# A change to a kernel

A Trainium2 kernel in raw Bass. Each change is traced through the code before it is run; then its result is given, and at the end why.

## The inputs

From the reference program:

~~~python
kernel_name = 'mk_sandwich_d1_jaxref_r4_d31c33'
~~~

The reference program's inputs, by name, type and shape:

~~~text
L0_attn_x: float32 [1, 2048, 1024]
L0_attn_Wq: float32 [1024, 1024]
L0_attn_Wkv: float32 [1024, 512]
L0_attn_Wo: float32 [1024, 1024]
L0_attn_bo: float32 [1024]
L0_ffn_gate_Wq: int32 [2752, 512]
L0_ffn_up_Wq: int32 [2752, 512]
L0_ffn_down_Wq: int32 [1024, 1376]
L0_ffn_gate_scale: float32 [2752, 16]
L0_ffn_gate_zero: float32 [2752, 16]
L0_ffn_up_scale: float32 [2752, 16]
L0_ffn_up_zero: float32 [2752, 16]
L0_ffn_down_scale: float32 [1024, 43]
L0_ffn_down_zero: float32 [1024, 43]
~~~

## The kernel

This version passes the check below. Parts that the changes do not touch are left out, as marked.

~~~python
from contextlib import ExitStack
import concourse.bass as bass
from concourse import mybir
P = 128
BANK = 512
F32, F16, BF16, I32 = mybir.dt.float32, mybir.dt.float16, mybir.dt.bfloat16, mybir.dt.int32
ALU = mybir.AluOpType
ACT = mybir.ActivationFunctionType
AX = mybir.AxisListType
EPS = 1e-5
HEADS, GROUPS = 32, 8
QGROUP = 64
XS = 16.0
WS = 1024.0
QS = 16.0
CS = 64.0
HS = 16.0
MS = QS * QS
MASKED = -1.0e30
LEAST = -3.0e38
def build_constants(nc, ident, identb, causal, ones, sem):
    zeroed, made = sem("consts_zeroed"), sem("consts_made")
    with nc.Block() as block:
        @block.gpsimd
        def _(pool):
# ... lines 26 to 28 left out
            nc.gpsimd.memset(causal[:], 0.0).then_inc(zeroed, 1)
# ... lines 30 to 33 left out
            nc.gpsimd.affine_select(out=causal[:], in_=causal[:], compare_op=ALU.is_ge, fill=MASKED, base=0,
                                    pattern=[[-1, P]], channel_multiplier=1).then_inc(made, 1)
class RowNorm:
    def __init__(self, nc, ctx, sem, name, in_scale, out_scale):
        self.nc = nc
        self.keep, self.root_scale = in_scale ** -2, (in_scale / out_scale) ** 2
        sb = lambda n, s: ctx.enter_context(nc.sbuf_tensor(f"{name}_{n}", s, F32))
        self.stats, self.mv = sb("stats", [P, 2, 2, 6]), sb("mv", [P, 2, 2])
        self.var, self.root, self.rstd = sb("var", [P, 2]), sb("root", [P, 2]), sb("rstd", [P, 2])
        self.stats_done, self.stats_seen, self.aggr_done, self.var_done, self.root_done, self.rstd_done = (
            sem(f"{name}_{n}") for n in
            ("stats_done", "stats_seen", "aggr_done", "var_done", "root_done", "rstd_done"))
    def on_vector(self, dve, r, wait_source, source, target, done):
        nc = self.nc
        for s in range(2):
            wait_source(s)
            rows = source(s)
            half = rows.shape[-1] // 2
            nc.vector.bn_stats(self.stats[:, s, 0, :], rows[:, 0:half])
            nc.vector.bn_stats(self.stats[:, s, 1, :], rows[:, half:]).then_inc(self.stats_done, 1)
        dve.wait_ge(self.stats_done, 2 * r + 2)
        dve.sem_inc(self.stats_seen, 1)
# ... lines 56 to 70 left out
def project_qk(nc, x, wq, wkv, ident, x_hi, x_lo, w_hi, w_lo, wv_hi, wv_lo, qk_hi, qk_lo, sem):
    T, D = x.shape
    KC = D // P
    QK = qk_hi.shape[0]
    NB, TILES, COLS = T // BANK, BANK // P, QK // P
# ... lines 76 to 78 left out
    assert COLS == 2 * RING
# ... lines 80 to 89 left out
    with ExitStack() as ctx:
        sb = lambda n, s, d=F32: ctx.enter_context(nc.sbuf_tensor("b_" + n, s, d))
        X, XN = sb("x", [P, TILES, D]), sb("xn", [P, TILES, D])
        W = sb("w", [P, WBUF, D + 2 * VC])
        HI, LO = sb("hi", [P, RING, BANK], F16), sb("lo", [P, RING, BANK], F16)
        norm = RowNorm(nc, ctx, sem, "b_norm", 1.0, XS)
        XT = ctx.enter_context(nc.psum_tensor("b_xt", [P, KC * P], F32))
        PS = ctx.enter_context(nc.psum_tensor("b_ps", [P, RING, BANK], F32))
        block = ctx.enter_context(nc.Block())
        def turned_rows(b, s):
            if isinstance(b, int) and b == 0 and s in (1, 2):
                return PS[:, 2 * s - 2:2 * s, :].rearrange("p c t -> p (c t)")
            return XT[:]
        def of_kind(ap, kind):
            return ap.rearrange("p (g two d) -> p two g d", two=2, g=GROUPS)[:, kind]
        def columns(w, wv, i, kind):
            return (wv[:, i, :] if kind else w[:, i, D:D + VC]).rearrange("p (g d) -> p g d", g=GROUPS)
        def tile(x, b, s):
            return x[:, :, bass.ds((TILES * b + s) * P, P)]
        def all_blocks(eng, body):
            body(0, first=True, last=False)
            with eng.Fori(1, NB - 1) as b:
                body(b, first=False, last=False)
            body(NB - 1, first=False, last=True)
        @block.sync
        def _(sp):
            def load_tile(b, s):
                sp.dma_start(X[:, s, :], x[bass.ds((TILES * b + s) * P, P), :]).then_inc(x_loaded[s], 16)
            def body(b, first, last):
                if not last:
                    for s in range(TILES):
                        sp.wait_ge(norm_done, TILES * b + s + 1)
                        load_tile(b + 1, s)
                for c in range(COLS):
                    r = c % RING
                    sp.wait_ge(hi_done, COLS * b + c + 1)
                    sp.dma_start(qk_hi[c * P:(c + 1) * P, bass.ds(b * BANK, BANK)], HI[:, r, :]
                                 ).then_inc(hi_stored[r], 16)
                    sp.wait_ge(lo_done, COLS * b + c + 1)
                    sp.dma_start(qk_lo[c * P:(c + 1) * P, bass.ds(b * BANK, BANK)], LO[:, r, :]
                                 ).then_inc(lo_stored[r], 16)
            for s in range(TILES):
                load_tile(0, s)
            for i in range(KC):
                if i >= WBUF:
                    sp.wait_ge(w_cut_lo, 3 * (i - WBUF) + 3)
                sp.dma_start(W[:, i % WBUF, 0:D], wq[i * P:(i + 1) * P, :]).then_inc(w_loaded[i % WBUF], 16)
                sp.dma_start(W[:, i % WBUF, D:], wkv[i * P:(i + 1) * P, :]).then_inc(w_loaded[i % WBUF], 16)
            all_blocks(sp, body)
# ... lines 139 to 142 left out
        def _(pe):
            def turn(b, s):
                pe.wait_ge(norm_done, TILES * b + s + 1)
                if isinstance(b, int) and b == 0:
# ... lines 147 to 153 left out
            def column_chunk(b, c, k):
                wh, wl = (w[:, k, c * P:(c + 1) * P] for w in (w_hi, w_lo))
                xh, xl = (x[:, k, bass.ds(b * BANK, BANK)] for x in (x_hi, x_lo))
# ... lines 157 to 160 left out
            def body(b, first, last):
                pe.wait_ge(x_cut_lo, TILES * b + TILES)
                if first:
                    for k in range(KC):
                        pe.wait_ge(w_cut_lo, 3 * k + 3)
                        for c in range(RING):
                            done = column_chunk(b, c, k)
                            if k == KC - 1:
                                done.then_inc(product, 1)
                for c in range(COLS):
                    if not (first and c < RING):
                        pe.wait_ge(lo_done, COLS * b + c + 1 - RING)
                        for k in range(KC):
                            done = column_chunk(b, c, k)
                        done.then_inc(product, 1)
                    if c in TURN_AFTER and not last:
                        turn(b + 1, TURN_AFTER[c])
            for s in range(TILES):
                turn(0, s)
            all_blocks(pe, body)
        @block.scalar
        def _(act):
# ... lines 183 to 186 left out
            def body(b, first, last):
                for c in range(COLS):
                    if not (first and c < RING):
                        act.wait_ge(hi_stored[c % RING], 16 * (2 * b + c // RING))
                    act.wait_ge(product, COLS * b + c + 1)
                    nc.scalar.activation(HI[:, c % RING, :], PS[:, c % RING, :], ACT.Copy, scale=out_scale
                                         ).then_inc(hi_done, 1)
                    if not last:
                        if c in NORM_AFTER:
                            norm.on_scalar(act, 2 * (b + 1) + NORM_AFTER[c])
                        if c in TURN_AFTER:
                            cut_tile(b + 1, TURN_AFTER[c])
# ... lines 199 to 202 left out
            for i in range(KC):
                act.wait_ge(w_loaded[i % WBUF], 32 * (i // WBUF) + 32)
                nc.scalar.activation(w_hi[:, i, 0:D], W[:, i % WBUF, 0:D], ACT.Copy, scale=WS).then_inc(w_cut_hi, 1)
                for kind in range(2):
                    nc.scalar.activation(columns(w_hi, wv_hi, i, kind), of_kind(W[:, i % WBUF, D:], kind),
                                         ACT.Copy, scale=WS).then_inc(w_cut_hi, 1)
            all_blocks(act, body)
        @block.vector
        def _(dve):
            def normalise_pair(b, pair):
                at = 2 * pair
                norm.on_vector(dve, 2 * b + pair, lambda s: dve.wait_ge(x_loaded[at + s], 16 * b + 16),
                               lambda s: X[:, at + s, :], lambda s: XN[:, at + s, :], norm_done)
# ... lines 216 to 219 left out
            def body(b, first, last):
                for c in range(COLS):
                    if not (first and c < RING):
                        dve.wait_ge(lo_stored[c % RING], 16 * (2 * b + c // RING))
                    dve.wait_ge(hi_done, COLS * b + c + 1)
                    nc.vector.scalar_tensor_tensor(LO[:, c % RING, :], PS[:, c % RING, :], out_scale,
                                                   HI[:, c % RING, :], ALU.mult, ALU.subtract).then_inc(lo_done, 1)
                    if not last:
                        if c in NORM_AFTER:
                            normalise_pair(b + 1, NORM_AFTER[c])
                        if c in TURN_AFTER:
                            cut_tile(b + 1, TURN_AFTER[c])
            for pair in range(2):
                normalise_pair(0, pair)
            for s in range(TILES):
                cut_tile(0, s)
            for i in range(KC):
                dve.wait_ge(w_cut_hi, 3 * i + 3)
                nc.vector.scalar_tensor_tensor(w_lo[:, i, 0:D], W[:, i % WBUF, 0:D], WS, w_hi[:, i, 0:D],
                                               ALU.mult, ALU.subtract).then_inc(w_cut_lo, 1)
                for kind in range(2):
                    nc.vector.scalar_tensor_tensor(
                        columns(w_lo, wv_lo, i, kind), of_kind(W[:, i % WBUF, D:], kind), WS, columns(w_hi, wv_hi, i, kind),
                        ALU.mult, ALU.subtract).then_inc(w_cut_lo, 1)
            all_blocks(dve, body)
def attend(nc, x_hi, x_lo, wv_hi, wv_lo, qk_hi, qk_lo, v_sb, ident, identb, causal, ones, c_hi, c_lo, sem):
    T = qk_hi.shape[1]
    D = c_hi.shape[1] * P
    HD = D // HEADS
# ... lines 249 to 273 stand in the diff
        last, at = first + TPB * (b + 1) - 1, 0
        for a in range(first, last, 2):
            if a + 1 == last or (b == NB - 1 and a == last - 3):
                alone = [(a, 1), (a + 1, 1)]
            else:
                alone = [(a, 2)]
                pairs.append(a)
            for first_step, count in alone:
                at = max(at, first_step + (1 if count == 1 else 4))
                place_of[first_step] = at
                sums_of_block.append((b, first_step, count))
    sum_order = sorted(sums_of_block, key=lambda e: (place_of[e[1]], e[1]))
    SUMS = len(sum_order)
    sum_of_step = {a + i: n for n, (_, a, count) in enumerate(sum_order) for i in range(count)}
    last_sum = {b: max(n for n, e in enumerate(sum_order) if e[0] == b) for b in range(NB)}
    first_sum = {b: min(n for n, e in enumerate(sum_order) if e[0] == b) for b in range(NB)}
    def sums_in(s):
# ... lines 291 to 297 stand in the diff
    inverted, spread = sem("c_inverted"), sem("c_spread")
    v_product, v_done, values_ready = sem("c_v_product"), sem("c_v_done"), sem("c_values_ready")
    ctx_hi_done, ctx_lo_done, filled = sem("c_ctx_hi_done"), sem("c_ctx_lo_done"), sem("c_filled")
    S2_FREE, PROB_FREE, SUM_FREE, C_FREE, CN_FREE = 2, SUMS, 1, 2, 2
# ... lines 302 to 380 stand in the diff
                    last = nc.tensor.matmul(S2[:, h % 2, j:BANK], K[:, buf, k * P:(k + 1) * P],
                                            Q[:, buf, h, b * BANK + j:(b + 1) * BANK], start=True, stop=not diag)
                    if diag:
                        last = nc.tensor.matmul(S2[:, h % 2, j:j + P], causal[:], identb[:], start=False, stop=True)
                    last.then_inc(scores_done, 1)
            def products(g, s):
                b, k = steps[s]
                j, _ = diagonal(s)
                if s == 0:
                    pe.wait_ge(values_ready, g + 1)
                pe.wait_ge(exp_done, REP * STEPS * g + REP * s + REP + S2_FREE)
                if k == 0:
                    pe.wait_ge(ctx_read, NB * g + b + SUM_FREE)
                for h in range(REP):
                    last = nc.tensor.matmul(CTX[h * HD:(h + 1) * HD, j:BANK], V[:, k, :],
                                            PROB[:, REP * (s % RING) + h, j:BANK],
                                            start=(k == 0), stop=(k == TPB * (b + 1) - 1))
                last.then_inc(pv_done, 1)
            def sums(g, place):
                for n in sums_in(place):
                    b, s, count = sum_order[n]
                    j, _ = diagonal(s)
                    if n == first_sum[b]:
                        pe.wait_ge(sum_read, NB * g + b + SUM_FREE)
                    if count == 2:
                        pe.wait_ge(added, len(pairs) * g + pairs.index(s) + 1)
                    for h in range(REP):
                        last = nc.tensor.matmul(SUM[h * HD:(h + 1) * HD, j:BANK], ones[:],
                                                PROB[:, REP * (s % RING) + h, j:BANK],
                                                start=(n == first_sum[b]), stop=(n == last_sum[b]))
                    last.then_inc(sums_done, 1)
            def half_value_tile(i, half):
                if half == 0 and i >= 2:
                    pe.wait_ge(v_done, i - 1)
                KC = x_hi.shape[1]
                for k in range(half * KC // 2, (half + 1) * KC // 2):
                    xh, xl = (x[:, k, i * P:(i + 1) * P] for x in (x_hi, x_lo))
                    o = S2[:, i % 2, 0:VC]
                    nc.tensor.matmul(o, xh, wv_hi[:, k, :], start=(k == 0), stop=False)
                    nc.tensor.matmul(o, xh, wv_lo[:, k, :], start=False, stop=False)
# ... lines 421 to 465 stand in the diff
            act.sem_inc(ctx_read, SUM_FREE)
            for i in range(NT):
                act.wait_ge(v_product, i + 1)
                nc.scalar.activation(v_sb[:, i, :], S2[:, i % 2, 0:VC], ACT.Copy, scale=1.0 / (XS * WS)
                                     ).then_inc(v_done, 1)
            def read_context(g, b, s):
                act.wait_ge(pv_done, STEPS * g + s + 1)
                act.wait_ge(normed, NB * g + b - 1 + C_FREE)
                nc.scalar.activation(C[:, b % 2, :], CTX[:, :], ACT.Copy, scale=CS).then_inc(ctx_read, 1)
            with act.Fori(0, GROUPS) as g:
                for s in range(STEPS):
                    j, _ = diagonal(s)
                    before = sum_of_step[s - RING] + SUMS if s >= RING else sum_of_step[s - RING + STEPS]
                    act.wait_ge(sums_done, SUMS * g + before + 1)
                    for h in range(REP):
                        act.wait_ge(scores_done, REP * STEPS * g + REP * s + h + 1)
                        nc.scalar.activation(PROB[:, REP * (s % RING) + h, j:BANK], S2[:, h % 2, j:BANK], ACT.Exp,
                                             scale=exp_scale).then_inc(exp_done, 1)
                    if s - 1 in last_of:
                        read_context(g, last_of[s - 1], s - 1)
                read_context(g, NB - 1, STEPS - 1)
# ... lines 487 to 518 stand in the diff
                if i == 0:
                    dve.wait_ge(sums_done, SUMS * g + last_sum[b] + 1 + PROB_FREE)
                    nc.vector.transpose(ST[:, :], SUM[:, :]).then_inc(sum_read, 1)
                elif i == 1:
                    dve.wait_ge(sum_read, n + 1 + SUM_FREE)
                    nc.vector.reciprocal(RT[:, :], ST[:, 0:BANK:HD]).then_inc(inverted, 1)
                else:
                    dve.wait_ge(inverted, n + 1)
                    dve.wait_ge(normed, n + C_FREE)
                    nc.vector.transpose(R[:, :], RT[:].rearrange("p (c o) -> p c o", o=1)
                                        .broadcast_to([P, BANK // HD, HD])).then_inc(spread, 1)
            def normalise(g, b):
                n = NB * g + b
                dve.wait_ge(ctx_lo_done, n - 1 + CN_FREE)
# ... lines 533 to 540 stand in the diff
                        if i < PIECES:
# ... lines 542 to 554 stand in the diff
                                join_maxima(g + 1)
# ... lines 556 to 566 stand in the diff
        @block.gpsimd
        def _(pool):
            def take_values(g):
                nc.gpsimd.tensor_copy(V[:, :, :], v_sb[:, :, bass.ds(g * HD, HD)]).then_inc(values_ready, 1)
            def cut_context(g, b):
                n = NB * g + b
                at = slice(b * BANK, (b + 1) * BANK)
                pool.wait_ge(normed, n + 1 + C_FREE)
                nc.gpsimd.tensor_copy(c_hi[:, g, at], CN[:, b % 2, :]).then_inc(ctx_hi_done, 1)
                pool.wait_ge(ctx_hi_done, n + 1)
                nc.gpsimd.tensor_tensor(c_lo[:, g, at], CN[:, b % 2, :], c_hi[:, g, at], ALU.subtract
                                        ).then_inc(ctx_lo_done, 1)
            def add_pair(g, n):
                a = pairs[n]
                j, _ = diagonal(a + 1)
                pool.wait_ge(pv_done, STEPS * g + a + 1)
                pool.wait_ge(exp_done, REP * (STEPS * g + a + 2) + S2_FREE)
                for h in range(REP):
                    one, two = (PROB[:, REP * (t % RING) + h, j:BANK] for t in (a, a + 1))
                    last = nc.gpsimd.tensor_tensor(one, one, two, ALU.add)
                last.then_inc(added, 1)
            pool.sem_inc(ctx_lo_done, CN_FREE)
            pool.wait_ge(v_done, NT)
            take_values(0)
            def body(g, first_group):
                cuts = {}
                for b in range(NB - 1):
                    last = TPB * (b + 1) * (b + 2) // 2 - 1
                    cuts[min(a for a in pairs if a >= last + 5)] = (g, b)
                for n, a in enumerate(pairs):
                    if a in cuts:
                        cut_context(*cuts[a])
                    add_pair(g, n)
                    if n == 0 and not first_group:
                        cut_context(g - 1, NB - 1)
                pool.wait_ge(pv_done, STEPS * g + STEPS)
                take_values((g + 1) % GROUPS)
            body(0, True)
            with pool.Fori(1, GROUPS) as g:
                body(g, False)
            cut_context(GROUPS - 1, NB - 1)
def project_context(nc, c_hi, c_lo, wo, bo, x, x1_dram, ident, x2_hi, x2_lo, sem):
    KC, T = c_hi.shape[1], c_hi.shape[2]
    D = KC * P
    PAIRS = T // P // 2
# ... lines 612 to 616 left out
    with ExitStack() as ctx:
        sb = lambda n, s, d=F32: ctx.enter_context(nc.sbuf_tensor("d_" + n, s, d))
        WO, BO = sb("wo", [P, 2, D]), sb("bo", [P, D])
        wo_hi, wo_lo = sb("wo_hi", [P, KC, D], F16), sb("wo_lo", [P, KC, D], F16)
        X, Y, X1, XN = (sb(n, [P, 2, D]) for n in ("x", "y", "x1", "xn"))
        y_norm = RowNorm(nc, ctx, sem, "d_y_norm", 1.0, 1.0)
        x_norm = RowNorm(nc, ctx, sem, "d_x_norm", 1.0, XS)
        YP = ctx.enter_context(nc.psum_tensor("d_yp", [P, 2, D], F32))
        XT = ctx.enter_context(nc.psum_tensor("d_xt", [P, 2, D], F32))
        raw = [t[:, s, :] for t in (WO, XN, X1, Y) for s in range(2)]
        assert len(raw) == KC
        block = ctx.enter_context(nc.Block())
        def tokens(i, s):
            return bass.ds((2 * i + s) * P, P)
        @block.sync
        def _(sp):
            def load_rows(i):
                for s in range(2):
                    sp.dma_start(X[:, s, :], x[tokens(i, s), :]).then_inc(x_loaded[s], 16)
# ... lines 636 to 641 left out
            sp.dma_start(BO[:], bo.rearrange("(o n) -> o n", o=1).broadcast_to([P, D])).then_inc(bo_loaded, 16)
            load_rows(0)
            with sp.Fori(0, PAIRS - 1) as i:
# ... lines 645 to 650 left out
        def _(pe):
            def product_chunk(i, s, k):
                ch, cl = (c[:, k, tokens(i, s)] for c in (c_hi, c_lo))
                for stat, w, a, z in ((ch, wo_hi, 1, 0), (ch, wo_lo, 0, 0), (cl, wo_hi, 0, 1)):
                    for n in range(0, D, BANK):
                        last = nc.tensor.matmul(YP[:, s, n:n + BANK], stat, w[:, k, n:n + BANK],
# ... lines 657 to 678 left out
            with pe.Fori(2, PAIRS) as i:
# ... lines 680 to 685 left out
        def _(dve):
# ... lines 687 to 695 left out
            def body(i, first=False, last=False):
                read_product(i, 1)
                y_norm.on_vector(dve, i, lambda s: dve.wait_ge(y_read, 2 * i + s + 1),
                                 lambda s: Y[:, s, :], lambda s: Y[:, s, :], y_normed)
                if not first:
                    cut_turned(i - 1)
                if not last:
                    dve.wait_ge(x1_done, 2 * i + 1)
                    read_product(i + 1, 0)
                x_norm.on_vector(dve, i, lambda s: dve.wait_ge(x1_done, 2 * i + s + 1),
                                 lambda s: X1[:, s, :], lambda s: XN[:, s, :], norm_done)
# ... lines 707 to 712 left out
            body(0, first=True)
            with dve.Fori(1, PAIRS - 1) as i:
                body(i)
            body(PAIRS - 1, last=True)
            cut_turned(PAIRS - 1)
        @block.scalar
        def _(act):
# ... lines 720 to 729 left out
            with act.Fori(1, PAIRS) as i:
# ... lines 731 to 735 left out
        def _(pool):
            def residual(i, first):
                for s in range(2):
# ... lines 739 to 742 left out
                    nc.gpsimd.tensor_tensor(X1[:, s, :], X[:, s, :], Y[:, s, :], ALU.add).then_inc(x1_done, 1)
            residual(0, True)
            with pool.Fori(1, PAIRS) as i:
                residual(i, False)
def gate_and_up(nc, x2_hi, x2_lo, quantised, ident, wd_hi, wd_lo, h_hi, h_lo, sem):
    KC, T = x2_hi.shape[1], x2_hi.shape[2]
    D = KC * P
    NB = T // BANK
    gate_q, up_q, down_q = (packed for packed, _, _ in quantised)
    inter = gate_q.shape[0]
    FULL, REST = inter // P, inter % P
    CHUNKS = FULL + (REST > 0)
    assert CHUNKS % 2 == 0 and 0 < REST and REST % QGROUP == 0 and NB == 4
    GROUPS_IN, GROUPS_MID = D // QGROUP, inter // QGROUP
# ... lines 757 to 766 left out
    with ExitStack() as ctx:
        sb = lambda n, s, d=F32: ctx.enter_context(nc.sbuf_tensor("e_" + n, s, d))
        scales = [sb(f"{n}_s", [P, CHUNKS, GROUPS_IN]) for n in ("gate", "up")] + [sb("down_s", [P, KC, GROUPS_MID])]
        zeros = [sb(f"{n}_z", [P, CHUNKS, GROUPS_IN]) for n in ("gate", "up")] + [sb("down_z", [P, KC, GROUPS_MID])]
        RAW, NIBBLES = sb("raw", [P, 2, D // 2], I32), sb("nibbles", [P, D], I32)
        W = sb("w", [P, 2, D])
        w_hi, w_lo = (sb(n, [P, 2, 2, KC, P], F16) for n in ("w_hi", "w_lo"))
        SILU, H = sb("silu", [P, 2, BANK]), sb("h", [P, 2, BANK])
        HH, HL = sb("hh", [P, 2, BANK], F16), sb("hl", [P, 2, BANK], F16)
        WT = ctx.enter_context(nc.psum_tensor("e_wt", [P, 2, D], F32))
        GP = ctx.enter_context(nc.psum_tensor("e_gp", [P, 2, BANK], F32))
        UP_ = ctx.enter_context(nc.psum_tensor("e_up", [P, 2, BANK], F32))
# ... lines 779 to 784 left out
        def after(chunk):
            j, parity = chunk
            return (j, 1) if parity == 0 else (j + 1, 0)
        def weights(chunk, kind):
            j, parity = chunk
            return 6 * j + 3 * parity + kind, (parity + kind) % 2
        def wait_positive(eng, signal, value):
            if not (isinstance(value, int) and value <= 0):
                eng.wait_ge(signal, value)
# ... lines 794 to 802 left out
        def grouped(ap, kind, chunk):
            rows, packed = extent(kind, chunk)
# ... lines 805 to 830 left out
        def _(sp):
            def load_tables(kind):
                for buf, src in ((zeros[kind], quantised[kind][2]), (scales[kind], quantised[kind][1])):
                    if kind == DOWN:
                        sp.dma_start(buf[:], src.rearrange("(k p) g -> p k g", p=P)).then_inc(tables_loaded[kind], 16)
                    else:
                        sp.dma_start(buf[:, 0:FULL, :], src[0:FULL * P, :].rearrange("(c p) g -> p c g", p=P)
                                     ).then_inc(tables_loaded[kind], 16)
                        sp.dma_start(buf[0:REST, FULL, :], src[FULL * P:, :]).then_inc(tables_loaded[kind], 16)
            for s in range(2):
                sp.sem_inc(hi_stored[s], 16)
                sp.sem_inc(lo_stored[s], 16)
            def load(chunk, kind):
                m, slot = weights(chunk, kind)
                n, c = height(chunk), number(chunk)
                rows, packed = extent(kind, chunk)
# ... lines 847 to 852 left out
                sp.dma_start(dst, src).then_inc(raw_loaded[slot], 16)
# ... lines 854 to 871 left out
        def _(pe):
            def prepare(chunk, kind):
                m, slot = weights(chunk, kind)
# ... lines 875 to 885 left out
            def multiply(chunk, coming):
                c, n, parity = number(chunk), height(chunk), chunk[1]
                for b in range(NB):
                    if b == 0:
                        pe.wait_ge(cut_lo, 6 * chunk[0] + 3 * parity + 2)
# ... lines 891 to 904 left out
        def _(dve):
            dve.sem_inc(h_done, FREE)
            def unpack(chunk, kind):
                m, slot = weights(chunk, kind)
                rows, packed = extent(kind, chunk)
                wait_positive(dve, shifted, m)
                dve.wait_ge(raw_loaded[slot], 16 * (3 * chunk[0] + (3 * chunk[1] + kind) // 2 + 1))
# ... lines 912 to 919 left out
            def cut(chunk, kind):
                m, _ = weights(chunk, kind)
# ... lines 922 to 936 left out
            all_chunks(dve, (unpack, cut), multiply, lambda kind: dve.wait_ge(tables_loaded[kind], 32 if kind == DOWN else 64))
        @block.scalar
        def _(act):
            def prepare(chunk, kind):
                m, _ = weights(chunk, kind)
# ... lines 942 to 958 left out
        def _(pool):
            pool.sem_inc(lo_done, FREE)
# ... lines 961 to 964 left out
            def prepare(chunk, kind):
                m, slot = weights(chunk, kind)
# ... lines 967 to 979 left out
def project_down(nc, h_hi, h_lo, wd_hi, wd_lo, x1_dram, out, sem):
    CHUNKS, D = wd_hi.shape[1], wd_hi.shape[2]
    inter, T = h_hi.shape
# ... lines 983 to 986 left out
    part_loaded = [sem(f"f_part_loaded{part}") for part in range(2)]
# ... lines 988 to 990 left out
    product, normed, added, cleared = sem("f_product"), sem("f_normed"), sem("f_added"), sem("f_cleared")
    with ExitStack() as ctx:
        sb = lambda n, s, d=F32: ctx.enter_context(nc.sbuf_tensor("f_" + n, s, d))
        H_HI, H_LO = (sb(n, [P, 2, CHUNKS, BLOCK], F16) for n in ("h_hi", "h_lo"))
        X = sb("x", [P, 2, 2, D])
# ... lines 996 to 999 left out
        def rows(i, u):
            return bass.ds((2 * i + u) * BLOCK, BLOCK)
        @block.sync
        def _(sp):
            def load_first():
                for part, at in enumerate((slice(0, HALF), slice(HALF, FULL))):
                    for buf, src in ((H_HI, h_hi), (H_LO, h_lo)):
                        sp.dma_start(buf[:, 0, at, :], src[at.start * P:at.stop * P, rows(0, 0)]
                                     .rearrange("(c p) t -> p c t", p=P)).then_inc(part_loaded[part], 16)
                        if part:
                            sp.dma_start(buf[0:REST, 0, FULL, :], src[FULL * P:, rows(0, 0)]
                                         ).then_inc(part_loaded[part], 16)
                sp.dma_start(X[:, 0], x1_dram[rows(0, 0), :].rearrange("(s p) d -> p s d", p=P)
                             ).then_inc(x_loaded[0], 16)
            def load(i, u):
                for buf, src in ((H_HI, h_hi), (H_LO, h_lo)):
                    sp.dma_start(buf[:, u, 0:FULL, :], src[0:FULL * P, rows(i, u)].rearrange("(c p) t -> p c t", p=P)
                                 ).then_inc(h_loaded[u], 16)
                    sp.dma_start(buf[0:REST, u, FULL, :], src[FULL * P:, rows(i, u)]).then_inc(h_loaded[u], 16)
                sp.dma_start(X[:, u], x1_dram[rows(i, u), :].rearrange("(s p) d -> p s d", p=P)
                             ).then_inc(x_loaded[u], 16)
            def store(i, u):
                sp.wait_ge(added, 4 * i + 2 * u + 2)
                sp.dma_start(out[rows(i, u), :].rearrange("(s p) d -> p s d", p=P), Z[:, u]).then_inc(stored[u], 16)
# ... lines 1024 to 1034 left out
        def _(pe):
            pe.wait_ge(cleared, 1)
            def block_product(i, u, first):
                if not (first and u == 0):
                    pe.wait_ge(h_loaded[u], 64 * i + 64 * u)
                for s in range(2):
                    if not first:
                        pe.wait_ge(normed, 4 * i + 2 * u + s - 3)
# ... lines 1043 to 1057 left out
        def _(dve):
# ... lines 1059 to 1069 left out
        def _(act):
# ... lines 1071 to 1073 left out
        def _(pool):
# ... lines 1075 to 1078 left out
            with pool.Fori(0, ROUNDS) as i:
                for u in range(2):
                    pool.wait_ge(x_loaded[u], 16 * i + 16)
                    for s in range(2):
                        pool.wait_ge(normed, 4 * i + 2 * u + s + 1)
                        nc.gpsimd.tensor_tensor(Z[:, u, s, :], X[:, u, s, :], Z[:, u, s, :], ALU.add
                                                ).then_inc(added, 1)
def sandwich_layer(nc, x, wq, wkv, wo, bo, gate_q, up_q, down_q, gate_s, gate_z, up_s, up_z,
                   down_s, down_z, out):
    T, D = x.shape
    NT, KC = T // P, D // P
    VC = wkv.shape[1] // 2
    QK = D + VC
    inter = gate_q.shape[0]
    qk_hi, qk_lo = (nc.dram_tensor(n, (QK, T), F16).ap() for n in ("qk_hi", "qk_lo"))
    h_hi, h_lo = (nc.dram_tensor(n, (inter, T), F16).ap() for n in ("h_hi", "h_lo"))
    x1_dram = nc.dram_tensor("x1_dram", (T, D), F32).ap()
    with ExitStack() as whole:
        def sem(name):
            return whole.enter_context(nc.semaphore(name))
        def tensor(stack, name, shape, dtype, side="left"):
            return stack.enter_context(nc.sbuf_tensor(name, shape, dtype, side=side))
        ident, identb = tensor(whole, "ident", [P, P], F32), tensor(whole, "identb", [P, P], BF16)
        causal, ones = tensor(whole, "causal", [P, P], BF16), tensor(whole, "ones", [P, D // HEADS], F32)
        build_constants(nc, ident, identb, causal, ones, sem)
        with ExitStack() as context:
            c_hi, c_lo = (tensor(context, n, [P, KC, T], F16) for n in ("c_hi", "c_lo"))
            with ExitStack() as attention:
                v_sb = tensor(attention, "v_sb", [P, NT, VC], F32, "right")
                wv_hi, wv_lo = (tensor(attention, n, [P, KC, VC], F16, "right") for n in ("wv_hi", "wv_lo"))
                with ExitStack() as stage:
                    w_hi, w_lo = (tensor(stage, n, [P, KC, QK], F16) for n in ("w_hi", "w_lo"))
                    project_qk(nc, x, wq, wkv, ident, c_hi, c_lo, w_hi, w_lo, wv_hi, wv_lo, qk_hi, qk_lo, sem)
                attend(nc, c_hi, c_lo, wv_hi, wv_lo, qk_hi, qk_lo, v_sb, ident, identb, causal, ones, c_hi, c_lo, sem)
# ... lines 1113 to 1123 left out
def kernel(**inputs):
# ... lines 1125 to 1130 left out
    for name in INPUTS:
# ... lines 1132 to 1135 left out
        args.append(nc.dram_tensor(name, a.shape, mybir.dt.from_np(a.dtype), kind="ExternalInput").ap())
    args.append(nc.dram_tensor("out", shape[1:], F32, kind="ExternalOutput").ap())
# ... lines 1138 to 1140 left out
~~~

## The check

Each version is built for the chip and then run in the instruction-level simulator with its race detector on. The run must end, and the outputs must be finite and agree with the reference within bounds. A version can fail by a data race, a semaphore race, a deadlock, NaN or inf, wrong values, a read of memory that it has not written, or a refusal by the build. The simulator fills memory that was never written with NaN and refuses most reads of bytes that still belong to an earlier tile.

## Change 1, to the kernel above

~~~diff
--- before.py
+++ after.py
@@ -249,25 +249,32 @@
     NT, NB, REP = T // P, T // BANK, HEADS // GROUPS
     TPB = BANK // P
     STACK = 3 * HD
-    UNIT = 2 * BANK
     RING = 5
     exp_scale = float(HD) ** -0.5 / MS
     VC = wv_hi.shape[2]
+    assert REP * HD == P and GROUPS % 2 == 0
     steps = [(b, k) for b in range(NB) for k in range(TPB * (b + 1))]
     STEPS = len(steps)
     last_of = {s: b for s, (b, k) in enumerate(steps) if k == TPB * (b + 1) - 1}
-    assert T == 2 * UNIT
-    half = NT // 2
-    units = [unit for h in range(REP) for a in range(half)
-             for unit in ((h, half + a, 0), (h, a, 0), (h, NT - 1 - a, 1))]
-    UNITS = len(units)
+    step_width = [BANK - max(0, k - TPB * b) * P for b, k in steps]
+    TURN = STEPS - 3
     EARLY = NT // 4
-    PART = UNITS // (2 * (NT - EARLY))
+    tiles = [(t, u) for t in range(NT) for u in range(t // TPB + 1)]
+    UNITS = len(tiles)
     SLOTS = UNITS + 1
-    width = [BANK - max(0, k - TPB * b) * P for b, k in steps]
-    TURN = STEPS - 3
-    share = [min(UNITS, -(-UNITS * sum(width[:s]) // sum(width[:TURN]))) for s in range(STEPS + 1)]
-    units_in = [range(share[s], share[s + 1]) for s in range(STEPS)]
+    def unit_width(tile):
+        t, u = tile
+        return min(BANK, (t + 1) * P - u * BANK)
+    waiting = {w: [tile for tile in tiles if unit_width(tile) == w] for w in range(P, BANK + P, P)}
+    in_step = [[waiting[w].pop(0)] if s < TURN else [] for s, w in enumerate(step_width)]
+    narrow = [s for s in range(TPB, TURN) if step_width[s] < BANK]
+    for w in sorted(waiting, reverse=True):
+        for tile in waiting[w]:
+            in_step[next(s for s in narrow if step_width[s] == w and len(in_step[s]) == 1)].append(tile)
+    units = [tile for row in in_step for tile in row]
+    assert len(units) == UNITS and sorted(units) == tiles
+    first_in = [sum(len(row) for row in in_step[:s]) for s in range(STEPS)]
+    units_in = [range(first_in[s], first_in[s] + len(in_step[s])) for s in range(STEPS)]
     sums_of_block, place_of, pairs = [], {}, []
     for b in range(NB):
         first = TPB * b * (b + 1) // 2
@@ -291,7 +298,7 @@
         return [n for n, e in enumerate(sum_order) if place_of[e[1]] == s]
     added = sem("c_added")
     sums_done = sem("c_sums_done")
-    loaded, max_stored, buffer_free = sem("c_loaded"), sem("c_max_stored"), sem("c_buffer_free")
+    stack_loaded, heads_loaded, max_stored = sem("c_stack_loaded"), sem("c_heads_loaded"), sem("c_max_stored")
     unit_done, maxed, max_done = sem("c_unit_done"), sem("c_maxed"), sem("c_max_done")
     scores_done, exp_done, pv_done = sem("c_scores_done"), sem("c_exp_done"), sem("c_pv_done")
     ctx_read, sum_read, normed = sem("c_ctx_read"), sem("c_sum_read"), sem("c_normed")
@@ -302,79 +309,89 @@
     with ExitStack() as ctx:
         sb = lambda n, s, d=F32: ctx.enter_context(nc.sbuf_tensor("c_" + n, s, d))
         ps = lambda n, s, d=F32: ctx.enter_context(nc.psum_tensor("c_" + n, s, d))
-        Q, K = sb("q", [STACK + 1, 3, REP, T], F16), sb("k", [STACK + 1, 3, T], F16)
+        Q, K = sb("q", [STACK + 1, 2, REP, T], F16), sb("k", [STACK + 1, 2, T], F16)
+        QH, KH = sb("qh", [P, 2, T], F16), sb("kh", [P, 2, T], F16)
         V = sb("v", [P, NT, HD])
         PROB = sb("prob", [P, RING * REP, BANK])
-        MAXES, NEGMAX = sb("maxes", [P, NT * REP, 2]), sb("negmax", [P, P])
+        MAXES, NEGMAX = sb("maxes", [P, REP, NT, NB]), sb("negmax", [P, P])
         MROW = sb("mrow", [NT * REP, P], F16)
         C, R, CN = sb("c", [P, 2, BANK]), sb("r", [P, BANK]), sb("cn", [P, 2, BANK])
         ST, RT = sb("st", [P, BANK]), sb("rt", [P, BANK // HD])
-        S1 = ps("s1", [P, 2, UNIT])
+        S1 = ps("s1", [P, REP, BANK])
         S2 = ps("s2", [P, 2, BANK])
         CTX, SUM = ps("ctx", [P, BANK]), ps("sum", [P, BANK])
         block = ctx.enter_context(nc.Block())
         def diagonal(s):
             b, k = steps[s]
             return max(0, k - TPB * b) * P, k >= TPB * b
+        def all_groups(eng, body):
+            body(0, 0)
+            body(1, 1)
+            with eng.Fori(1, GROUPS // 2 - 1) as i:
+                for parity in range(2):
+                    body(2 * i + parity, parity)
+            body(GROUPS - 2, 0)
+            body(GROUPS - 1, 1)
+        def is_first(g):
+            return isinstance(g, int) and g == 0
+        def is_last(g):
+            return isinstance(g, int) and g == GROUPS - 1
         @block.sync
         def _(sp):
-            def load_group(g, buf):
+            def load_stack(g, buf):
                 qrows, krows = bass.ds(g * P, P), bass.ds(D + g * HD, HD)
                 for row, (qs, ks) in enumerate(((qk_hi, qk_hi), (qk_lo, qk_hi), (qk_hi, qk_lo))):
                     part = slice(row * HD, (row + 1) * HD)
                     sp.dma_start(Q[part, buf], qs[qrows, :].rearrange("(h d) t -> d h t", d=HD)
-                                 ).then_inc(loaded, 16)
-                    sp.dma_start(K[part, buf], ks[krows, :]).then_inc(loaded, 16)
+                                 ).then_inc(stack_loaded, 16)
+                    sp.dma_start(K[part, buf], ks[krows, :]).then_inc(stack_loaded, 16)
+            def load_heads(g, buf):
+                sp.dma_start(QH[:, buf, :], qk_hi[bass.ds(g * P, P), :]).then_inc(heads_loaded, 16)
+                for h in range(REP):
+                    sp.dma_start(KH[h * HD:(h + 1) * HD, buf, :], qk_hi[bass.ds(D + g * HD, HD), :]
+                                 ).then_inc(heads_loaded, 16)
             def store_maxima(g, buf):
                 sp.wait_ge(maxed, SLOTS * g + SLOTS)
                 sp.dma_start(Q[STACK:STACK + 1, buf].rearrange("o h (t q) -> o (h t) q", q=P),
                              MROW[:, :]).then_inc(max_stored, 16)
-            load_group(0, 0)
-            sp.wait_ge(loaded, 96)
-            load_group(1, 1)
+            load_heads(0, 0)
+            load_stack(0, 0)
+            load_heads(1, 1)
             store_maxima(0, 0)
-            sp.wait_ge(loaded, 192)
-            load_group(2, 2)
-            store_maxima(1, 1)
-            with sp.Fori(1, GROUPS - 2) as g:
-                sp.wait_ge(loaded, 96 * g + 192)
-                sp.sem_inc(buffer_free, 1)
-                sp.wait_ge(scores_done, REP * STEPS * g)
-                sp.sem_inc(buffer_free, 1)
-                load_group(g + 2, (g + 2) % 3)
-                store_maxima(g + 1, (g + 1) % 3)
-            store_maxima(GROUPS - 1, (GROUPS - 1) % 3)
-        def bodies(eng, body, ahead):
-            ahead()
-            with eng.Fori(0, GROUPS - 1) as g:
-                body(g, True)
-            body(GROUPS - 1, False)
+            def body(g, parity):
+                if is_last(g):
+                    return
+                if not is_first(g):
+                    sp.wait_ge(scores_done, REP * STEPS * g)
+                load_stack(g + 1, 1 - parity)
+                if not (isinstance(g, int) and g >= GROUPS - 2):
+                    sp.wait_ge(maxed, SLOTS * g + SLOTS)
+                    load_heads(g + 2, parity)
+                store_maxima(g + 1, 1 - parity)
+            all_groups(sp, body)
+            sp.wait_ge(max_stored, 16 * GROUPS)
         @block.tensor
         def _(pe):
-            def unit(g, n):
-                h, t, u = units[n]
-                buf, slot = g % 3, n % 2
-                free = SLOTS * g + (n - 1 if n else 0)
-                if not (isinstance(free, int) and free <= 0):
-                    pe.wait_ge(maxed, free)
-                end = min(UNIT, (t + 1) * P - u * UNIT)
-                for c in range(0, end, BANK):
-                    n_c = min(BANK, end - c)
-                    diag = u * UNIT + c + n_c == (t + 1) * P
-                    last = nc.tensor.matmul(S1[:, slot, c:c + n_c], Q[0:STACK, buf, h, t * P:(t + 1) * P],
-                                            K[0:STACK, buf, u * UNIT + c:u * UNIT + c + n_c],
-                                            start=True, stop=not diag)
-                    if diag:
-                        last = nc.tensor.matmul(S1[:, slot, c + n_c - P:c + n_c], identb[:], causal[:],
-                                                start=False, stop=True)
+            def unit(g, buf, n):
+                t, u = units[n]
+                w = unit_width(units[n])
+                diag = u == t // TPB
+                if not (is_first(g) and n == 0):
+                    pe.wait_ge(maxed, SLOTS * g + n)
+                for h in range(REP):
+                    rows = slice(h * HD, (h + 1) * HD)
+                    last = nc.tensor.matmul(S1[:, h, 0:w], QH[rows, buf, t * P:(t + 1) * P],
+                                            KH[rows, buf, u * BANK:u * BANK + w], start=True, stop=not diag)
+                if diag:
+                    for h in range(REP):
+                        last = nc.tensor.matmul(S1[:, h, w - P:w], identb[:], causal[:], start=False, stop=True)
                 last.then_inc(unit_done, 1)
             def turn_maxima(g):
                 pe.wait_ge(max_done, g + 1)
                 nc.tensor.transpose(S1[:, 0, 0:P], NEGMAX[:, :], ident[:]).then_inc(unit_done, 1)
-            def scores(g, s, heads):
+            def scores(g, buf, s, heads):
                 b, k = steps[s]
                 j, diag = diagonal(s)
-                buf = g % 3
                 for h in heads:
                     n = REP * STEPS * g + REP * s + h
                     pe.wait_ge(exp_done, n - 1 + S2_FREE)
@@ -421,45 +438,39 @@
                     last = nc.tensor.matmul(o, xl, wv_hi[:, k, :], start=False, stop=(k == KC - 1))
                 if half:
                     last.then_inc(v_product, 1)
-            def ahead():
-                pe.sem_inc(sums_done, PROB_FREE)
-                halves = [(i, half) for i in range(NT) for half in range(2)]
-                for _ in range(2 * EARLY):
+            pe.sem_inc(sums_done, PROB_FREE)
+            halves = [(i, half) for i in range(NT) for half in range(2)]
+            for _ in range(2 * EARLY):
+                half_value_tile(*halves.pop(0))
+            pe.wait_ge(heads_loaded, 80)
+            for n in range(UNITS):
+                unit(0, 0, n)
+                if halves:
                     half_value_tile(*halves.pop(0))
-                pe.wait_ge(loaded, 96)
-                for n in range(UNITS):
-                    unit(0, n)
-                    if halves and n % PART == PART - 1:
-                        half_value_tile(*halves.pop(0))
-                turn_maxima(0)
-                pe.wait_ge(v_done, NT)
-            def body(g, first_pass):
+            turn_maxima(0)
+            pe.wait_ge(v_done, NT)
+            def body(g, parity):
+                more = not is_last(g)
+                pe.wait_ge(stack_loaded, 96 * g + 96)
                 pe.wait_ge(max_stored, 16 * g + 16)
-                if first_pass:
-                    pe.wait_ge(loaded, 96 * g + 192)
-                cut = (0, 4, 5, 8, 12)
-                def some_units(s, part):
-                    if first_pass:
-                        n = units_in[s]
-                        for i in n[-(-len(n) * cut[part] // 12):-(-len(n) * cut[part + 1] // 12)]:
-                            unit(g + 1, i)
+                if more:
+                    pe.wait_ge(heads_loaded, 80 * g + 160)
                 for s in range(STEPS):
-                    scores(g, s, (0,))
-                    some_units(s, 0)
-                    scores(g, s, (1,))
+                    ns = list(units_in[s]) if more else []
+                    scores(g, parity, s, (0, 1))
                     if s:
                         products(g, s - 1)
-                    some_units(s, 1)
-                    scores(g, s, (2,))
-                    some_units(s, 2)
-                    scores(g, s, (3,))
+                    if ns and s and sums_in(s):
+                        unit(g + 1, 1 - parity, ns.pop(0))
+                    scores(g, parity, s, (2, 3))
                     sums(g, s)
-                    some_units(s, 3)
-                    if first_pass and s == TURN:
+                    for n in ns:
+                        unit(g + 1, 1 - parity, n)
+                    if more and s == TURN:
                         turn_maxima(g + 1)
                 products(g, STEPS - 1)
                 sums(g, STEPS)
-            bodies(pe, body, ahead)
+            all_groups(pe, body)
         @block.scalar
         def _(act):
             act.sem_inc(exp_done, S2_FREE)
@@ -487,32 +498,30 @@
         @block.vector
         def _(dve):
             def unit(g, n):
-                h, t, u = units[n]
-                end = min(UNIT, (t + 1) * P - u * UNIT)
+                t, u = units[n]
                 dve.wait_ge(unit_done, SLOTS * g + n + 1)
-                nc.vector.tensor_reduce(MAXES[:, h * NT + t, u:u + 1], S1[:, n % 2, 0:end],
+                nc.vector.tensor_reduce(MAXES[:, :, t, u], S1[:, :, 0:unit_width(units[n])],
                                         AX.X, ALU.max).then_inc(maxed, 1)
             def join_maxima(g):
                 dve.wait_ge(maxed, SLOTS * g + UNITS)
-                nc.vector.tensor_reduce(NEGMAX[:, 0:NT * REP], MAXES[:, :, :], AX.X, ALU.max, negate=True
-                                        ).then_inc(max_done, 1)
+                nc.vector.tensor_reduce(NEGMAX[:, 0:NT * REP], MAXES[:].rearrange("p h t u -> p (h t) u"),
+                                        AX.X, ALU.max, negate=True).then_inc(max_done, 1)
             def write_maxima(g):
-                if not (isinstance(g, int) and g == 0):
+                if not is_first(g):
                     dve.wait_ge(max_stored, 16 * g)
                 dve.wait_ge(unit_done, SLOTS * g + SLOTS)
                 nc.vector.tensor_scalar(MROW[:, :], S1[0:NT * REP, 0, 0:P], 1.0 / MS, None, ALU.mult
                                         ).then_inc(maxed, 1)
-            def ahead():
-                dve.sem_inc(sum_read, SUM_FREE)
-                dve.sem_inc(normed, C_FREE)
-                nc.vector.memset(MAXES[:], LEAST)
-                nc.vector.memset(NEGMAX[:], 0.0)
-                nc.vector.memset(K[STACK:STACK + 1, :, :], MS).then_inc(filled, 1)
-                dve.wait_ge(filled, 1)
-                for n in range(UNITS):
-                    unit(0, n)
-                join_maxima(0)
-                write_maxima(0)
+            dve.sem_inc(sum_read, SUM_FREE)
+            dve.sem_inc(normed, C_FREE)
+            nc.vector.memset(MAXES[:], LEAST)
+            nc.vector.memset(NEGMAX[:], 0.0)
+            nc.vector.memset(K[STACK:STACK + 1, :, :], MS).then_inc(filled, 1)
+            dve.wait_ge(filled, 1)
+            for n in range(UNITS):
+                unit(0, n)
+            join_maxima(0)
+            write_maxima(0)
             PIECES = 3
             def invert_piece(g, b, i):
                 n = NB * g + b
@@ -533,8 +542,9 @@
                 dve.wait_ge(ctx_read, n + 1 + SUM_FREE)
                 dve.wait_ge(spread, n + 1)
                 nc.vector.tensor_tensor(CN[:, b % 2, :], C[:, b % 2, :], R[:], ALU.mult).then_inc(normed, 1)
-            def body(g, first_pass, first_group):
-                left = [] if first_group else [(g - 1, NB - 1, i) for i in range(PIECES + 1)]
+            def body(g, parity):
+                more = not is_last(g)
+                left = [] if is_first(g) else [(g - 1, NB - 1, i) for i in range(PIECES + 1)]
                 def one_piece():
                     if left:
                         of, b, i = left.pop(0)
@@ -542,13 +552,13 @@
                             invert_piece(of, b, i)
                         else:
                             normalise(of, b)
-                if first_pass:
+                if more:
                     dve.wait_ge(max_done, g + 1)
                 for s in range(STEPS):
                     if s - 2 in last_of:
                         left += [(g, last_of[s - 2], i) for i in range(PIECES + 1)]
                     one_piece()
-                    if first_pass:
+                    if more:
                         for n in units_in[s]:
                             unit(g + 1, n)
                             if n == UNITS - 1:
@@ -556,11 +566,7 @@
                         if s == TURN:
                             write_maxima(g + 1)
                 assert not left
-            ahead()
-            body(0, True, True)
-            with dve.Fori(1, GROUPS - 1) as g:
-                body(g, True, False)
-            body(GROUPS - 1, False, False)
+            all_groups(dve, body)
             for i in range(PIECES):
                 invert_piece(GROUPS - 1, NB - 1, i)
             normalise(GROUPS - 1, NB - 1)
~~~

### Trace

1. Hunk by hunk.
- Hunk 1: the unit list becomes `tiles` of (t, u), ordered through `in_step`; `UNITS`, `SLOTS`, `units_in`.
- Hunk 2: `loaded` and `buffer_free` give way to `stack_loaded` and `heads_loaded`.
- Hunk 3: Q and K go from 3 to 2 buffers; QH and KH are new; MAXES is reshaped; S1 becomes [P, REP, BANK]. `all_groups` is added, the sync stream rewritten, and PE `unit` covers four heads.
- Hunk 4: PE prologue and body, with new waits.
- Hunks 5 to 8: vector `unit`, `join_maxima`, `write_maxima`, and the body moved to `all_groups`.

2. Does the schedule build? `REP * HD == P` and 8 groups fit HD=32, D=1024. A `jaxref_r4` layer with T=2048 (the removed assert asked T == 2·UNIT = 2048) gives NT=16, NB=4, STEPS=4+8+12+16=40. Tiles: 4·(1+2+3+4)=40. Widths 512/384/256/128 occur 28/4/4/4 times, both among tiles and among steps. TURN=37, so steps 37, 38 and 39 (384, 256, 128) take nothing, leaving one tile of each of those widths. `narrow` holds 9, 10, 11, 21, 22, 23, and the leftovers go to 9, 10, 11. Total 37+3=40; the assert holds, and n=39 sits in step 36, before the turn at 37.

3. Space. Q and K lose 16384+4096 bytes per partition; QH and KH add 8192+8192; MAXES grows from 512 to 1024. The net is a decrease. PSUM: S1 4 banks, S2 2, CTX 1, SUM 1, which is 8.

4. Are the maxima placed properly? `tensor_reduce(MAXES[:, :, t, u], S1[:, :, 0:w])` reduces [P,4,w] to [P,4]; "p h t u -> p (h t) u" gives NEGMAX column h·16+t, the order that `store_maxima` expects. Unwritten u entries hold LEAST from the memset. QH·KH leaves out the lo products, but the maximum is only a shift, shared by numerator and sum, so the small error cancels.

5. S1 reuse, now single-buffered. PE unit n waits `maxed >= 41g+n`: n=0 of g=1 waits 41, which includes `write_maxima(0)`; n=39 waits 80. Vector unit n waits `unit_done >= 41g+n+1`. The handshake alternates without a cycle. `turn_maxima` waits `max_done`, which follows `maxed >= 41g+40`. That `maxed` wait closes S1.

6. Row tiles. The four K=32 matmuls start at partitions 0, 32, 64, 96 and write four separate banks, as the Trainium skill's PSUM page asks of different row tiles. The causal matmul then writes bank h with K=128, overlapping row group h; the TensorE page says matmuls complete in program order. Whether a 32-row tile followed by a full-height one in the same bank needs more, the Trainium skill does not say. No fault is established here.

7. Buffer reuse. `load_stack(g+1, 1-parity)` overwrites group g-1's buffer after `scores_done >= 160g`, meaning all scores through g-1. `load_heads(g+2, parity)` overwrites group g's heads after `maxed >= 41g+41`, so all its units are reduced. Loads of heads: 0, 1, then 2 to 7 from g=0..5. Stores: 0 to 7, final 128. Every PE wait has a supplier: `80g+160` at g=6 is 640 = 8·80. No deadlock appears.

8. Which increments meet each load wait? Removed with the old stream were `sp.wait_ge(loaded, 96)`, `sp.wait_ge(loaded, 192)` and, in the loop, `sp.wait_ge(loaded, 96 * g + 192)`. Each held back the next loads until the previous ones had all landed. The new prologue runs `load_heads(0, 0)`, `load_stack(0, 0)`, `load_heads(1, 1)` with nothing between. `load_heads(0)` adds 5·16=80 to `heads_loaded`; `load_heads(1)` can add another 80 to the same semaphore at once. PE then does `pe.wait_ge(heads_loaded, 80)` and reads QH[:,0] and KH[:,0].

9. Could queue order close that? All are issued from SP, but the DMA page of the Trainium skill says completion is not FIFO per issuing engine, and that two DMAs in flight on one semaphore let a wait pass on the later one's early increments. HWDGE even posts 16-k immediately for k<16. So 80 may be made of part of group 0 and part of group 1, with a KH slice of group 0 not landed. No other wait on PE covers it: the value tiles before it wait only on `v_done`. The question stays open and becomes a fault.

10. The stack loads. After `load_stack(0)`, SP waits `maxed >= 41` in `store_maxima(0, 0)`, which depends on heads only. `body(0)` then issues `load_stack(1, 1)` with no wait on `stack_loaded`, while PE waits `stack_loaded >= 96`. The same ambiguity holds. Middle trip g=2: `load_stack(3)` follows `scores_done >= 320`, which proves group 1's stack, not group 2's, while PE waits 288 for group 2. The trip g=6 has the same form.

11. `max_stored`: `store_maxima(g+1)` follows `write_maxima(g+1)`, which waits `max_stored >= 16(g+1)`. One store is in flight at a time, so this one is clean.

12. Remaining vector parts: `dve.wait_ge(max_done, g + 1)` still stands before MAXES is rewritten; `invert_piece` and `normalise` keep their indices; `left` for g=0 stays empty through the integer test, and groups 2 to 5 take the carried branch.

13. Weighing. Arithmetic, space, S1 handshake and buffer reuse hold. The shared `heads_loaded` and `stack_loaded` with overlapping groups in flight break the rule that only the intended increments may meet a wait. The first to be met is `pe.wait_ge(heads_loaded, 80)`, structurally present on every schedule. Stale data would be its consequence, but the ambiguous wait is expected to be reported first, as a semaphore race. The residual doubt is whether the detector treats the loads of one queue as ordered.

Verdict before the run: it fails with a semaphore race (chance of passing: 10 in 100).

### Result

The version failed with a semaphore race.

~~~text
SemaphoreRace: PE (I-2204) waits for semaphore $138 c_heads_loaded >= 80, which can be met by SP (I-1942) (incremented it to 16), SP (I-1943) (incremented it to 32), SP (I-1944) (incremented it to 48), SP (I-1945) (incremented it to 64), SP (I-1946) (incremented it to 80) and also by SP (I-1953) (incremented it to 96), SP (I-1954) (incremented it to 112), SP (I-1955) (incremented it to 128), SP (I-1956) (incremented it to 144), SP (I-1957) (incremented it to 160): on hardware the wait may pass after either.
~~~

## Trying a fix

Step 8 found it: PE's wait for `c_heads_loaded >= 80` expects the five increments I-1942 to I-1946 of `load_heads(0, 0)`, but I-1953 to I-1957 of `load_heads(1, 1)` can supply counts too. Step 10 names the same slip on `stack_loaded`; later head loads share it.

~~~diff
--- before.py
+++ after.py
@@ -357,4 +357,5 @@
             load_heads(0, 0)
             load_stack(0, 0)
+            sp.wait_ge(heads_loaded, 80)
             load_heads(1, 1)
             store_maxima(0, 0)
@@ -364,7 +365,9 @@
                 if not is_first(g):
                     sp.wait_ge(scores_done, REP * STEPS * g)
+                sp.wait_ge(stack_loaded, 96 * g + 96)
                 load_stack(g + 1, 1 - parity)
                 if not (isinstance(g, int) and g >= GROUPS - 2):
                     sp.wait_ge(maxed, SLOTS * g + SLOTS)
+                    sp.wait_ge(heads_loaded, 80 * g + 160)
                     load_heads(g + 2, parity)
                 store_maxima(g + 1, 1 - parity)
~~~

Each new load is now ordered after every increment that earlier waits counted, so neither load semaphore is ambiguous. SP waits only for loads it already issued: at most 80 * 5 + 160 = 560 for heads and 96 * 6 + 96 = 672 for stacks, so no cycle arises. No memory or semaphore is added. The remaining risk is a fault hidden so far, such as the mixed row tiles in S1 or a hazard across groups. Chance of passing: 83 in 100.

The patched version passed the check.

The run confirms that the three waits on SP clear the reported race and bring no deadlock; it was not run on a chip. It tested the hunks only together, so the mend on `stack_loaded` is not proven alone. The patch cures the fault. It gives up the overlap of two groups' loads in flight on one semaphore, for instance `load_heads(1, 1)` beside `load_heads(0, 0)`.

## Why change 1 failed

A wait for a count proves that a group landed only if every later increment comes after the wait, or after the increments that it counted. The DMA page of the Trainium skill gives the ground: completion is not FIFO per issuing engine. In the old kernel `sp.wait_ge(loaded, 96)`, `sp.wait_ge(loaded, 192)` and `sp.wait_ge(loaded, 96 * g + 192)` gave that order.

A chip would be exposed too: such a shared count let stale partitions be read on trn2. PE could read part of `QH` or `KH` before it landed (not run).

The trace in hindsight. The forecast of the trace was right. Steps 8 and 9 decided it and hold: the first lists the removed `loaded` waits and the two sets of 80, the second rules out queue order. Recounted: 40 tiles, `SLOTS` 41, 640 = 8·80, and 288 against 320 in step 10. The result settles step 13's doubt: the detector does not treat these loads from one queue as ordered. The message did not reach step 10's second fault, on `stack_loaded`; the patched version orders those loads as well. Step 6's row tiles stand unchanged in the patched version, so the simulator accepts them; for the chip that remains open.

To carry over. When a change to DMA prefetching removes waits on a load semaphore, list which loads can be in flight on it at each consumer's wait. If a later group's loads can supply the same count, the wait does not prove that the earlier group landed.
